# A change to a kernel

A Trainium2 kernel in raw Bass. Each change is traced through the code before it is run; then its result is given, and at the end why.

## The inputs

From the reference program:

~~~python
kernel_name = 'mk_adj_seq_d4_adj_r2_a514d2'
~~~

The reference program's inputs, by name, type and shape:

~~~text
x: float32 [64, 128, 256]
adj: float32 [64, 128, 128]
L0_gnn_Wq: float32 [256, 256]
L0_gnn_bq: float32 [256]
L0_gnn_Wk: float32 [256, 256]
L0_gnn_bk: float32 [256]
L0_gnn_Wv: float32 [256, 256]
L0_gnn_bv: float32 [256]
L0_gnn_Wo: float32 [256, 256]
L0_gnn_bo: float32 [256]
L0_gnn_gamma: float32 [256]
L0_gnn_beta: float32 [256]
L1_gnn_fc_w: float32 [256, 256]
L1_gnn_fc_b: float32 [256]
L1_gnn_q_w: float32 [1, 256]
L1_gnn_q_b: float32 [1]
L1_gnn_k_w: float32 [1, 256]
L1_gnn_k_b: float32 [1]
L2_gnn_W_q: float32 [256, 256]
L2_gnn_b_q: float32 [256]
L2_gnn_W_k: float32 [256, 256]
L2_gnn_b_k: float32 [256]
L2_gnn_W_v: float32 [256, 256]
L2_gnn_b_v: float32 [256]
L2_gnn_w_g: float32 [512]
L2_gnn_b_g: float32 []
L3_gnn_W_fc: float32 [256, 256]
L3_gnn_b_fc: float32 [256]
L3_gnn_w_q: float32 [256, 1]
L3_gnn_b_q: float32 [1]
L3_gnn_w_k: float32 [256, 1]
L3_gnn_b_k: float32 [1]
~~~

## The kernel

This version passes the check below. Parts that the changes do not touch are left out, as marked.

~~~python
from contextlib import ExitStack
import concourse.bass as bass
from concourse import mybir
FP32 = mybir.dt.float32
FP32R = mybir.dt.float32r
BF16 = mybir.dt.bfloat16
ALU = mybir.AluOpType
ACT = mybir.ActivationFunctionType
AX = mybir.AxisListType
B, N, D, H = 64, 128, 256, 8
DK = D // H
P = 128
KT = D // P
HPT = P // DK
PAIRS = B // 2
PN = 2 * N
DV = DK + 1
DX = D + 2
# ... lines 19 to 23 left out
MASKED = 1e9
LEAKY = 0.01
W_SLOTS = ["q0", "k0", "v0", "o0", "fc1", "q2", "k2", "v2", "fc3"]
B_SLOTS = ["v0", "o0", "fc1", "v2", "fc3"]
def wait(eng, sem, value):
    if isinstance(value, int) and value <= 0:
        return
    eng.wait_ge(sem, value)
def steps(eng, first, last, even_first, even_end, emit):
    for t in range(first, even_first):
        emit(t, t % 2)
    with eng.Fori(even_first, even_end - 1, 2) as t:
        emit(t, 0)
        emit(t + 1, 1)
    for t in range(even_end, last + 1):
        emit(t, t % 2)
def within(t, lo, hi):
    return not isinstance(t, int) or lo <= t < hi
def build(nc, x, adj, weights, fc_rev, qk_w, bias_cols, bias_rows, qk_b, gamma, beta, w_g, b_g, eye, out):
    ctx = ExitStack()
    with ctx:
        def sb(name, shape, dt=FP32):
            return ctx.enter_context(nc.sbuf_tensor(name, shape, dt))
        def sem(name):
            return ctx.enter_context(nc.semaphore(name))
        X = sb("X", [P, B * D])
        ADJ = sb("ADJ", [P, B * N])
        w_hi = sb("w_hi", [P, len(W_SLOTS), KT, DX], FP32R)
        w_lo = sb("w_lo", [P, len(W_SLOTS), KT, DX], FP32R)
        ident = sb("ident", [P, P])
        bcol = sb("bcol", [P, 4, KT])
        brow = sb("brow", [96, len(B_SLOTS), DX], BF16)
        ones3 = sb("ones3", [96, P], BF16)
        gamma_b = sb("gamma_b", [P, D])
        beta_b = sb("beta_b", [P, D])
        xin = sb("xin", [P, 2, 2, D])
# ... lines 60 to 66 stand in the diff
        node_b = sb("node_b", [P, 2, 2, 2])
        log_adj = sb("log_adj", [P, 2, 2, N])
        edge_b = sb("edge_b", [P, 2, 2, N])
        att = sb("att", [P, 2, H, N])
        attT = sb("attT", [P, 2, H, N])
        rsum = sb("rsum", [P, 2, H])
        onorm = sb("onorm", [P, 2, D])
        oT_hi = sb("oT_hi", [P, KT, PN], FP32R)
        oT_lo = sb("oT_lo", [P, KT, PN], FP32R)
        yres = sb("yres", [P, 2, D])
        stats = sb("stats", [P, 2, 6])
        mv = sb("mv", [P, 2, 2])
        veps = sb("veps", [P, 2, 1])
        rstd = sb("rstd", [P, 2, 1])
# ... lines 81 to 95 stand in the diff
        XO, QK, VY, PV = bank
        load_x = [sem(f"load_x{c}") for c in range(CHUNKS)]
        load_adj = [sem(f"load_adj{c}") for c in range(CHUNKS)]
# ... lines 99 to 103 left out
        prepared = sem("prepared")
# ... lines 105 to 107 left out
        Xg = X[:, :].rearrange("p (g d) -> p g d", d=D)
        Ag = ADJ[:, :].rearrange("p (g n) -> p g n", n=N)
# ... lines 110 to 130 left out
        def slot(names, name):
            return names.index(name)
        FC = [slot(W_SLOTS, "fc1"), slot(W_SLOTS, "fc3")]
        WV2 = slot(W_SLOTS, "v2")
        FB = [slot(B_SLOTS, "fc1"), slot(B_SLOTS, "fc3")]
# ... lines 136 to 145 left out
        def scalar_prep(act):
            act.dma_start(ident[:, :], eye).then_inc(load_c, 16)
            act.dma_start(fc_raw, fc_rev).then_inc(load_c, 16)
            act.dma_start(qkw, qk_w).then_inc(load_c, 16)
            act.dma_start(bcol[:, :, :], bias_cols[:, 0:4, :]).then_inc(load_c, 16)
            act.dma_start(bfc, bias_cols[:, 4:6, :]).then_inc(load_c, 16)
            act.dma_start(row_raw[:, :, 0:D], bias_rows.partition_broadcast(96)).then_inc(load_c, 16)
            act.dma_start(qkb, qk_b.partition_broadcast(96)).then_inc(load_c, 16)
            act.dma_start(gamma_b[:, :], gamma.partition_broadcast(P)).then_inc(load_c, 16)
# ... lines 155 to 160 stand in the diff
            act.wait_ge(prepared, PREPARED)
            for c in range(LATE, CHUNKS):
# ... lines 163 to 169 stand in the diff
            nc.gpsimd.memset(ln_eps[:, :], LN_EPS).then_inc(prepared, 1)
            nc.gpsimd.memset(row_raw[:, :, D:DX], 0.0).then_inc(prep_p, 1)
            nc.gpsimd.memset(ones3[:, :], 0.0).then_inc(prep_p, 1)
            pool.wait_ge(prep_p, 2)
            for r in (0, 32, 64):
                nc.gpsimd.memset(ones3[r:r + 1, :], 1.0).then_inc(prepared, 1)
        def tensor_prep(pe):
            pe.wait_ge(load_c, 11 * 16)
            for f in range(2):
                for m in range(KT):
                    for t in range(KT):
                        mm = nc.tensor.matmul(PV[:, 4 * f + 2 * m:4 * f + 2 * m + 2],
                                              fc_raw[:, f, t, m * P:(m + 1) * P], qkw[:, f, t, :],
                                              start=(t == 0), stop=(t == KT - 1))
            mm.then_inc(prep_t, 1)
            for f in range(2):
                for t in range(KT):
                    mm = nc.tensor.matmul(VY[0:96, 2 * f:2 * f + 2],
                                          bfc[:, f, t:t + 1].broadcast_to([P, 96]), qkw[:, f, t, :],
                                          start=(t == 0), stop=(t == KT - 1))
            mm.then_inc(prep_t, 1)
        def vector_prep(dve):
            dve.wait_ge(load_w, 16)
            nc.vector.tensor_copy(w_hi[:, :, :, 0:D], w_raw).then_inc(prep_v, 1)
            dve.wait_ge(prep_v, 1)
            nc.vector.tensor_tensor(w_lo[:, :, :, 0:D], w_raw,
                                    w_hi[:, :, :, 0:D].bitcast(FP32), ALU.subtract).then_inc(prepared, 1)
# ... lines 197 to 231 left out
        PREPARED = 2 + 5 + 3 + 1 + 2 + 1 + 3
        def matmul3(o, l_hi, l_lo, r_hi, r_lo, start, stop):
            nc.tensor.matmul(o, l_hi, r_hi, start=start, stop=False)
            nc.tensor.matmul(o, l_lo, r_hi, start=False, stop=False)
            return nc.tensor.matmul(o, l_hi, r_lo, start=False, stop=stop)
        def projected(o, t, j, w, b, cols, par):
            nc.tensor.matmul(o, ones3[:, :], brow[:, b, 0:cols], start=True, stop=False)
            for k in range(KT):
                mm = matmul3(o, xT_hi[:, par, k, j * N:(j + 1) * N], xT_lo[:, par, k, j * N:(j + 1) * N],
                             w_hi[:, w, k, 0:cols], w_lo[:, w, k, 0:cols], False, k == KT - 1)
            return mm
# ... lines 243 to 257 left out
        def attention(layer):
            L = f"{layer}"
# ... lines 260 to 265 left out
            q_ready, q_done = sem("q_ready" + L), sem("q_done" + L)
            k_ready, k_done_a, k_done_v = sem("k_ready" + L), sem("k_done_a" + L), sem("k_done_v" + L)
            v_ready, v_done = sem("v_ready" + L), sem("v_done" + L)
            s_ready, max_done = sem("s_ready" + L), sem("max_done" + L)
            exp_half, mul_half = sem("exp_half" + L), sem("mul_half" + L)
            at_ready, at_done = sem("at_ready" + L), sem("at_done" + L)
            pv_ready, rec_done, norm_done = sem("pv_ready" + L), sem("rec_done" + L), sem("norm_done" + L)
            adj_ready = sem("adj_ready" + L)
            ot_ready, ot_hi, ot_lo = sem("ot_ready" + L), sem("ot_hi" + L), sem("ot_lo" + L)
            y_ready, res_done, st_done = sem("y_ready" + L), sem("res_done" + L), sem("st_done" + L)
            mv_done, ve_done, rstd_done = sem("mv_done" + L), sem("ve_done" + L), sem("rstd_done" + L)
            z_done = sem("z_done" + L)
            log_done, kb_ready, edge_done = sem("log_done" + L), sem("kb_ready" + L), sem("edge_done" + L)
            sum_done = sem("sum_done" + L)
            VB = [VY, XO]
            final = xfinal[layer]
            def start(eng):
                if layer:
                    eng.wait_ge(xfinal[layer - 1], B)
                else:
                    eng.wait_ge(prepared, PREPARED)
            progs["sync"].append(lambda sp: (start(sp), stage_x(sp, layer, staged, xt_ready)))
            def pool_step(t, par):
                for j in range(2):
                    g = 2 * t + j
                    wait(nc.gpsimd, mv_done, g + 1)
                    nc.gpsimd.tensor_tensor(veps[:, j, :], mv[:, j, 1:2], ln_eps[:, :], ALU.add)\
                        .then_inc(ve_done, 1)
                    wait(nc.gpsimd, ve_done, g + 1)
                    wait(nc.gpsimd, final, g - 1)
                    nc.gpsimd.tensor_tensor(rstd[:, j, :], veps[:, j, :], mhalf[:, :], ALU.pow)\
                        .then_inc(rstd_done, 1)
            def pool_prog(pool):
                if normed:
                    start(pool)
                    steps(pool, 0, PAIRS - 1, 2, PAIRS, pool_step)
            progs["gpsimd"].append(pool_prog)
            def transpose_x(pe, i, par):
# ... lines 304 to 310 stand in the diff
                    for j in range(2):
# ... lines 312 to 317 stand in the diff
                        mm = matmul3(o_bank[:, m * PN:(m + 1) * PN],
                                     w_hi[:, w, k, m * P:(m + 1) * P], w_lo[:, w, k, m * P:(m + 1) * P],
                                     xT_hi[:, par, k, :], xT_lo[:, par, k, :], k == 0, k == KT - 1)
                mm.then_inc(ready, 1)
            def scores(pe, g, j, par):
                if normed:
                    wait(pe, exp_half, 2 * g)
                else:
                    wait(pe, sum_done, g)
# ... lines 327 to 333 stand in the diff
                wait(pe, mul_half if normed else exp_half, 2 * g + 2)
                wait(pe, at_done, g)
                for h in range(H):
                    mm = nc.tensor.transpose(AT[:, h, :], att[:, j, h, :], ident[:, :])
                mm.then_inc(at_ready, 1)
            def values(pe, g, j, par):
                wait(pe, at_done, g + 1)
                wait(pe, norm_done, g)
                for h in range(H):
                    mm = nc.tensor.matmul(PV[:, h * DV:(h + 1) * DV], attT[:, j, h, :],
                                          V[:, par, j, h, :], start=True, stop=True)
                mm.then_inc(pv_ready, 1)
            def pe_step(t, par):
                pe = nc.tensor
                a, b, bp = 2 * (t - 1), 2 * (t - 1) + 1, 2 * (t - 1) - 1
# ... lines 349 to 354 stand in the diff
                    pe.wait_ge(k_done_v, t)
                    scores(pe, a, 0, 1 - par)
# ... lines 357 to 430 stand in the diff
                nc.scalar.copy(attT[:, j, :, :], AT[:, :, :]).then_inc(at_done, 1)
            def evac_x(act, i, par):
                act.wait_ge(xt_ready, i + 1)
                wait(act, k_ready, i - 1)
# ... lines 435 to 492 stand in the diff
                evac_x(act, 0, 0)
                steps(act, 0, PAIRS + 1, 4, PAIRS - 2, act_step)
            progs["scalar"].append(act_prog)
            def head_max(dve, g, j, epar):
                dve.wait_ge(s_ready, g + 1)
                wait(dve, exp_half, 2 * (g - 1))
                src = SC[:, :, :]
                if not normed:
                    dve.wait_ge(edge_done, g + 1)
                    wait(dve, at_ready, g - 1)
                    src = att[:, j, :, :]
                    nc.vector.tensor_tensor(src, SC[:, :, :],
                                            edge_b[:, epar, j, :].unsqueeze(1).broadcast_to([P, H, N]),
                                            ALU.add).then_inc(sum_done, 1)
                    dve.wait_ge(sum_done, g + 1)
                nc.vector.tensor_reduce(negmax[:, j, :], src, AX.X, ALU.max, negate=True)\
                    .then_inc(max_done, 1)
            def edge_bias(dve, t, par):
                dve.wait_ge(kb_ready, t + 1)
                dve.wait_ge(log_done, t + 1)
                wait(dve, sum_done, 2 * (t - 1))
                for j in range(2):
                    nc.vector.scalar_tensor_tensor(edge_b[:, par, j, :], VB[j][:, 3 * N:4 * N],
                                                   node_b[:, par, j, 0:1], log_adj[:, par, j, :],
                                                   ALU.add, ALU.add).then_inc(edge_done, 1)
            def clip_adj(dve, t, par):
                wait(dve, mul_half, 4 * (t - 1))
# ... lines 520 to 533 stand in the diff
                nc.vector.reciprocal(rsum[:, j, :], o[:, :, DK]).then_inc(rec_done, 1)
                dve.wait_ge(rec_done, g + 1)
            def finish_norm(dve, g, j, pair):
                norm(dve, g, j)
                o = PV[:, 0:H * DV].rearrange("p (h d) -> p h d", h=H)
                if normed:
                    wait(dve, ot_ready, pair)
                else:
                    wait(dve, final, g - 1)
                nc.vector.tensor_tensor(onorm[:, j, :].rearrange("p (h d) -> p h d", h=H), o[:, :, 0:DK],
                                        rsum[:, j, :].unsqueeze(2).broadcast_to([P, H, DK]),
                                        ALU.mult).then_inc(norm_done, 1)
                if not normed:
                    dve.wait_ge(norm_done, g + 1)
                    xg = X[:, bass.ds(g * D, D)]
                    nc.vector.tensor_tensor(xg, onorm[:, j, :], xg, ALU.add).then_inc(final, 1)
            def low_x(dve, i, par):
# ... lines 551 to 632 stand in the diff
            w = slot(W_SLOTS, "fc" + L)
            br = slot(B_SLOTS, "fc" + L)
            staged = [sem(f"staged{L}_{p}") for p in range(2)]
            xt_ready, xt_hi, xt_lo = sem("xt_ready" + L), sem("xt_hi" + L), sem("xt_lo" + L)
            v_ready, v_done = sem("v_ready" + L), sem("v_done" + L)
            kb_ready, logit_done, leaky_done = sem("kb_ready" + L), sem("logit_done" + L), sem("leaky_done" + L)
            max_done, exp_done, mask_ready = sem("max_done" + L), sem("exp_done" + L), sem("mask_ready" + L)
            pt_ready, pt_done, pv_ready, rec_done = (sem(n + L) for n in ("pt_ready", "pt_done", "pv_ready", "rec_done"))
            final = xfinal[layer]
            VB = [QK, VY]
            KB = SC[:, 0:2, :]
            PT = AT[:, 0:2, :]
# ... lines 645 to 647 left out
            def transpose_x(pe, i, par):
                pe.wait_ge(staged[par], 8 * (i - par) + 16)
                wait(pe, xt_lo, i)
                for k in range(KT):
                    for j in range(2):
                        mm = nc.tensor.transpose(XO[:, k * PN + j * N:k * PN + (j + 1) * N],
                                                 xin[:, par, j, k * P:(k + 1) * P], ident[:, :])
# ... lines 655 to 695 stand in the diff
                wait(act, v_ready, i - 1)
                nc.scalar.copy(xT_hi[:, par, :, :], XO[:, :].rearrange("p (k n) -> p k n", k=KT))\
# ... lines 698 to 726 stand in the diff
                nc.vector.tensor_tensor(xT_lo[:, par, :, :], XO[:, :].rearrange("p (k n) -> p k n", k=KT),
# ... lines 728 to 769 stand in the diff
                sp.wait_ge(xfinal[3], 2 * i + 2)
                sp.dma_start(out[bass.ds(i * 2, 2)].rearrange("g p d -> p g d"),
                             X[:, bass.ds(i * 2 * D, 2 * D)].rearrange("p (g d) -> p g d", g=2))\
                    .then_inc(stored, 16)
            sp.wait_ge(stored, 16 * PAIRS)
# ... lines 775 to 785 left out
        def _(sp):
            for part in progs["sync"]:
                part(sp)
# ... lines 789 to 839 left out
~~~

## The check

Each version is built for the chip and then run in the instruction-level simulator with its race detector on. The run must end, and the outputs must be finite and agree with the reference within bounds. A version can fail by a data race, a semaphore race, a deadlock, NaN or inf, wrong values, a read of memory that it has not written, or a refusal by the build. The simulator fills memory that was never written with NaN and refuses most reads of bytes that still belong to an earlier tile.

## Change 1, to the kernel above

~~~diff
--- before.py
+++ after.py
@@ -60,7 +60,7 @@
         xT_hi = sb("xT_hi", [P, 2, KT, PN], FP32R)
         xT_lo = sb("xT_lo", [P, 2, KT, PN], FP32R)
         QT = sb("QT", [P, 2, KT, PN])
-        KBD = sb("KBD", [P, KT, 2, HPT, N])
+        KBD = sb("KBD", [P, 2, KT, 2, HPT, N])
         V = sb("V", [P, 2, 2, H, DV])
         negmax = sb("negmax", [P, 2, H])
         adjw = sb("adjw", [P, 2, 2, N])
@@ -81,15 +81,14 @@
         mhalf = sb("mhalf", [P, 1])
         eps_col = sb("eps_col", [P, 1])
         ln_eps = sb("ln_eps", [P, 1])
-        VX = sb("VX", [P, 2, 2, DX])
-        mbias = sb("mbias", [P, 2, N])
-        logit = sb("logit", [P, 2, N])
-        leaky = sb("leaky", [P, 2, N])
+        spare = att[:, :, :, :].rearrange("p a h n -> p (a h n)")
+        VX = spare[:, 0:4 * DX].rearrange("p (a j d) -> p a j d", a=2, j=2)
+        mbias, logit, leaky = (spare[:, 4 * DX + n * PN:4 * DX + (n + 1) * PN].rearrange("p (j n) -> p j n", j=2)
+                               for n in range(3))
+        prob, probT = attT[:, 0, 0:2, :], attT[:, 0, 2:4, :]
         nmax1 = sb("nmax1", [P, 2])
-        prob = sb("prob", [P, 2, N])
         psum1 = sb("psum1", [P, 2])
-        prec = sb("prec", [P, 2])
-        probT = sb("probT", [P, 2, N])
+        prec = sb("prec", [P, 2, 2])
         bank = [ctx.enter_context(nc.psum_tensor(f"bank{n}", [P, 512], FP32)) for n in range(4)]
         SC = ctx.enter_context(nc.psum_tensor("SC", [P, H, N], FP32))
         AT = ctx.enter_context(nc.psum_tensor("AT", [P, H, N], FP32))
@@ -155,6 +154,7 @@
             act.dma_start(beta_b[:, :], beta.partition_broadcast(P)).then_inc(load_c, 16)
             act.dma_start(wg_raw, w_g).then_inc(load_c, 16)
             act.dma_start(bg, b_g.partition_broadcast(96)).then_inc(load_c, 16)
+            nc.scalar.preload_act_table_set("natural_log_exp_and_others")
             act.wait_ge(load_c, 11 * 16)
             for s in (0, 2):
                 nc.scalar.mul(bcol[:, s, :], bcol[:, s, :], float(DK) ** -0.5).then_inc(prepared, 1)
@@ -163,7 +163,7 @@
                 act.dma_start(Xg[:, G * c:G * (c + 1), :],
                               x[G * c:G * (c + 1)].rearrange("g p d -> p g d")).then_inc(load_x[c], 16)
         def gpsimd_prep(pool):
-            nc.gpsimd.memset(KBD[:, :, :, :, :], 0.0).then_inc(prepared, 1)
+            nc.gpsimd.memset(KBD[:, :, :, :, :, :], 0.0).then_inc(prepared, 1)
             nc.gpsimd.memset(V[:, :, :, :, DK:DV], 1.0).then_inc(prepared, 1)
             nc.gpsimd.memset(mhalf[:, :], -0.5).then_inc(prepared, 1)
             nc.gpsimd.memset(eps_col[:, :], ADJ_EPS).then_inc(prepared, 1)
@@ -304,7 +304,7 @@
                 pe.wait_ge(staged[par], 8 * (i - par) + 16)
                 wait(pe, xt_lo, i)
                 if normed:
-                    wait(pe, ot_lo, i - 2)
+                    wait(pe, ot_lo, i - 3)
                 else:
                     wait(pe, edge_done, 2 * i)
                 for k in range(KT):
@@ -312,6 +312,43 @@
                         mm = nc.tensor.transpose(XO[:, k * PN + j * N:k * PN + (j + 1) * N],
                                                  xin[:, par, j, k * P:(k + 1) * P], ident[:, :])
                 mm.then_inc(xt_ready, 1)
+            def transpose_out(pe, pair):
+                pe.wait_ge(norm_done, 2 * (pair + 1))
+                wait(pe, xt_lo, pair + 4 if not isinstance(pair, int) else min(pair + 4, PAIRS))
+                for k in range(KT):
+                    for j in range(2):
+                        mm = nc.tensor.transpose(XO[:, k * PN + j * N:k * PN + (j + 1) * N],
+                                                 onorm[:, j, k * P:(k + 1) * P], ident[:, :])
+                mm.then_inc(ot_ready, 1)
+            def project_out(pe, pair):
+                pe.wait_ge(ot_hi, pair + 1)
+                pe.wait_ge(ot_lo, pair + 1)
+                wait(pe, v_done, pair + 3 if not isinstance(pair, int) else min(pair + 3, PAIRS))
+                wo = slot(W_SLOTS, "o0")
+                for j in range(2):
+                    o = VY[:, j * D:(j + 1) * D]
+                    nc.tensor.matmul(o, ones3[:, :], brow[:, slot(B_SLOTS, "o0"), 0:D], start=True, stop=False)
+                    for k in range(KT):
+                        mm = matmul3(o, oT_hi[:, k, j * N:(j + 1) * N], oT_lo[:, k, j * N:(j + 1) * N],
+                                     w_hi[:, wo, k, 0:D], w_lo[:, wo, k, 0:D], False, k == KT - 1)
+                mm.then_inc(y_ready, 1)
+            def project_v(pe, t, par):
+                if normed:
+                    wait(pe, res_done, 2 * (t - 2))
+                else:
+                    wait(pe, xt_lo, t + 1)
+                    wait(pe, edge_done, 2 * t)
+                wait(pe, v_done, t)
+                for j in range(2):
+                    o = VY[:, j * D:(j + 1) * D] if normed else VB[j][:, 0:DX]
+                    mm = projected(o, t, j, wv, bv, D if normed else DX, par)
+                mm.then_inc(v_ready, 1)
+            def spread_keys(pe, t, par):
+                pe.wait_ge(v_done, t + 1)
+                for j in range(2):
+                    mm = nc.tensor.transpose(VB[j][:, 3 * N:4 * N],
+                                             node_b[:, par, j, 1:2].broadcast_to([P, P]), ident[:, :])
+                mm.then_inc(kb_ready, 1)
             def project_t(o_bank, w, par, ready):
                 for m in range(KT):
                     for k in range(KT):
@@ -327,7 +364,7 @@
                 for m in range(KT):
                     mm = nc.tensor.matmul(SC[:, m * HPT:(m + 1) * HPT, :].rearrange("p h n -> p (h n)"),
                                           QT[:, par, m, j * N:(j + 1) * N],
-                                          KBD[:, m, j, :, :].rearrange("p h n -> p (h n)"),
+                                          KBD[:, par, m, j, :, :].rearrange("p h n -> p (h n)"),
                                           start=True, stop=True)
                 mm.then_inc(s_ready, 1)
             def transpose_att(pe, g, j):
@@ -349,6 +386,7 @@
                 proj = within(t, 0, PAIRS)
                 here = within(t, 1, PAIRS + 1)
                 last = within(t, 2, PAIRS + 2)
+                more = within(t, -1, PAIRS - 1)
                 if here:
                     pe.wait_ge(q_done, t)
                     pe.wait_ge(k_done_a, t)
@@ -357,74 +395,50 @@
                 if proj:
                     pe.wait_ge(xt_hi, t + 1)
                     pe.wait_ge(xt_lo, t + 1)
+                    wait(pe, k_done_a, t)
+                    wait(pe, k_done_v, t)
                     project_t(QK, wq, par, q_ready)
                 if last:
                     transpose_att(pe, bp, 1)
+                if normed and more:
+                    transpose_x(pe, t + 1, 1 - par)
                 if proj:
-                    if normed:
-                        wait(pe, res_done, 2 * (t - 2))
-                    else:
-                        wait(pe, edge_done, 2 * t)
-                    wait(pe, v_done, t)
-                    for j in range(2):
-                        o = VY[:, j * D:(j + 1) * D] if normed else VB[j][:, 0:DX]
-                        mm = projected(o, t, j, wv, bv, D if normed else DX, par)
-                    mm.then_inc(v_ready, 1)
-                    pe.wait_ge(q_done, t + 1)
-                    project_t(QK, wk, par, k_ready)
+                    project_v(pe, t, par)
                 if last:
                     pe.wait_ge(v_done, t - 1)
                     values(pe, bp, 1, par)
-                if proj and not normed:
-                    pe.wait_ge(v_done, t + 1)
-                    for j in range(2):
-                        mm = nc.tensor.transpose(VB[j][:, 3 * N:4 * N],
-                                                 node_b[:, par, j, 1:2].broadcast_to([P, P]), ident[:, :])
-                    mm.then_inc(kb_ready, 1)
                 if here:
                     scores(pe, b, 1, 1 - par)
-                if last and normed:
-                    pe.wait_ge(norm_done, 2 * (t - 1))
-                    wait(pe, xt_lo, t + 1 if not isinstance(t, int) else min(t + 1, PAIRS))
-                    for k in range(KT):
-                        for j in range(2):
-                            mm = nc.tensor.transpose(XO[:, k * PN + j * N:k * PN + (j + 1) * N],
-                                                     onorm[:, j, k * P:(k + 1) * P], ident[:, :])
-                    mm.then_inc(ot_ready, 1)
+                if normed and last:
+                    transpose_out(pe, t - 2)
+                if proj:
+                    if not normed:
+                        spread_keys(pe, t, par)
+                    pe.wait_ge(q_done, t + 1)
+                    project_t(QK, wk, par, k_ready)
                 if here:
                     transpose_att(pe, a, 0)
-                if last and normed:
-                    pe.wait_ge(ot_hi, t - 1)
-                    pe.wait_ge(ot_lo, t - 1)
-                    wait(pe, v_done, t + 1 if not isinstance(t, int) else min(t + 1, PAIRS))
-                    for j in range(2):
-                        o = VY[:, j * D:(j + 1) * D]
-                        nc.tensor.matmul(o, ones3[:, :], brow[:, slot(B_SLOTS, "o0"), 0:D],
-                                         start=True, stop=False)
-                        for k in range(KT):
-                            wo = slot(W_SLOTS, "o0")
-                            mm = matmul3(o, oT_hi[:, k, j * N:(j + 1) * N], oT_lo[:, k, j * N:(j + 1) * N],
-                                         w_hi[:, wo, k, 0:D], w_lo[:, wo, k, 0:D], False, k == KT - 1)
-                    mm.then_inc(y_ready, 1)
+                if not normed and more:
+                    transpose_x(pe, t + 1, 1 - par)
+                if normed and last:
+                    project_out(pe, t - 2)
                 if here:
                     pe.wait_ge(v_done, t)
                     values(pe, a, 0, 1 - par)
-                if within(t, -1, PAIRS - 1):
-                    transpose_x(pe, t + 1, 1 - par)
             def pe_prog(pe):
                 start(pe)
                 transpose_x(pe, 0, 0)
                 steps(pe, 0, PAIRS + 1, 4, PAIRS - 2, pe_step)
             progs["tensor"].append(pe_prog)
-            def exps(act, g, j):
-                act.wait_ge(max_done, g + 1)
-                wait(act, at_ready, g - 1)
+            def exps(act, g, j, hf):
+                if hf == 0:
+                    act.wait_ge(max_done, g + 1)
+                    wait(act, at_ready, g - 1)
                 src = SC[:, :, :] if normed else att[:, j, :, :]
-                for h in range(H):
+                for h in range(hf * HPT, (hf + 1) * HPT):
                     ins = nc.scalar.activation(att[:, j, h, :], src[:, h, :], ACT.Exp,
                                                bias=negmax[:, j, h:h + 1])
-                    if h % HPT == HPT - 1:
-                        ins.then_inc(exp_half, 1)
+                ins.then_inc(exp_half, 1)
             def evac_att(act, g, j):
                 act.wait_ge(at_ready, g + 1)
                 wait(act, pv_ready, g - 1)
@@ -435,58 +449,73 @@
                 wait(act, v_ready, i - 1)
                 nc.scalar.copy(xT_hi[:, par, :, :], XO[:, :].rearrange("p (k n) -> p k n", k=KT))\
                     .then_inc(xt_hi, 1)
+            def evac_q(act, t, par):
+                act.wait_ge(q_ready, t + 1)
+                wait(act, s_ready, 2 * (t - 1))
+                for m in range(KT):
+                    ins = nc.scalar.activation(QT[:, par, m, :], QK[:, m * PN:(m + 1) * PN], ACT.Identity,
+                                               bias=bcol[:, cq, m:m + 1], scale=float(DK) ** -0.5)
+                ins.then_inc(q_done, 1)
+            def evac_k(act, t, par):
+                act.wait_ge(k_ready, t + 1)
+                wait(act, s_ready, 2 * (t - 1))
+                for m in range(KT):
+                    for r in range(2):
+                        q = slice(r * DK, (r + 1) * DK)
+                        ins = nc.scalar.activation(
+                            KBD[q, par, m, :, r, :], QK[q, m * PN:(m + 1) * PN].rearrange("p (j n) -> p j n", j=2),
+                            ACT.Identity, bias=bcol[q, ck, m:m + 1])
+                ins.then_inc(k_done_a, 1)
+            def evac_v(act, t, par):
+                act.wait_ge(v_ready, t + 1)
+                wait(act, pv_ready, 2 * (t - 1))
+                if normed:
+                    nc.scalar.copy(V[:, par, :, :, 0:DK],
+                                   VY[:, :].rearrange("p (j h d) -> p j h d", j=2, h=H)).then_inc(v_done, 1)
+                    return
+                wait(act, edge_done, 2 * (t - 1))
+                for j in range(2):
+                    nc.scalar.copy(V[:, par, j, :, 0:DK], VB[j][:, 0:D].rearrange("p (h d) -> p h d", h=H))
+                    ins = nc.scalar.copy(node_b[:, par, j, :], VB[j][:, D:DX])
+                ins.then_inc(v_done, 1)
+            def log_edges(act, t, par):
+                wait(act, edge_done, 2 * (t - 1))
+                nc.scalar.activation(log_adj[:, par, :, :].rearrange("p j n -> p (j n)"),
+                                     ADJ[:, bass.ds(t * PN, PN)], ACT.Ln, bias=eps_col[:, :])\
+                    .then_inc(log_done, 1)
+            def evac_out(act, pair):
+                act.wait_ge(ot_ready, pair + 1)
+                wait(act, y_ready, pair)
+                nc.scalar.copy(oT_hi[:, :, :], XO[:, :].rearrange("p (k n) -> p k n", k=KT)).then_inc(ot_hi, 1)
             def act_step(t, par):
                 act = nc.scalar
                 a, b, bp = 2 * (t - 1), 2 * (t - 1) + 1, 2 * (t - 1) - 1
                 proj = within(t, 0, PAIRS)
                 here = within(t, 1, PAIRS + 1)
                 last = within(t, 2, PAIRS + 2)
-                if here:
-                    exps(act, a, 0)
-                if proj:
-                    act.wait_ge(q_ready, t + 1)
-                    wait(act, s_ready, 2 * (t - 1))
-                    for m in range(KT):
-                        ins = nc.scalar.activation(QT[:, par, m, :], QK[:, m * PN:(m + 1) * PN], ACT.Identity,
-                                                   bias=bcol[:, cq, m:m + 1], scale=float(DK) ** -0.5)
-                    ins.then_inc(q_done, 1)
+                more = within(t, -1, PAIRS - 1)
+                if here:
+                    exps(act, a, 0, 0)
                 if last:
                     evac_att(act, bp, 1)
+                if here:
+                    exps(act, a, 0, 1)
+                if normed and more:
+                    evac_x(act, t + 1, 1 - par)
                 if proj:
-                    act.wait_ge(v_ready, t + 1)
-                    wait(act, pv_ready, 2 * (t - 1))
-                    if normed:
-                        nc.scalar.copy(V[:, par, :, :, 0:DK],
-                                       VY[:, :].rearrange("p (j h d) -> p j h d", j=2, h=H)).then_inc(v_done, 1)
-                    else:
-                        wait(act, edge_done, 2 * (t - 1))
-                        for j in range(2):
-                            nc.scalar.copy(V[:, par, j, :, 0:DK], VB[j][:, 0:D].rearrange("p (h d) -> p h d", h=H))
-                            ins = nc.scalar.copy(node_b[:, par, j, :], VB[j][:, D:DX])
-                        ins.then_inc(v_done, 1)
-                        nc.scalar.activation(log_adj[:, par, :, :].rearrange("p j n -> p (j n)"),
-                                             ADJ[:, bass.ds(t * PN, PN)], ACT.Ln, bias=eps_col[:, :])\
-                            .then_inc(log_done, 1)
-                if last and normed:
-                    act.wait_ge(ot_ready, t - 1)
-                    wait(act, y_ready, t - 2)
-                    nc.scalar.copy(oT_hi[:, :, :], XO[:, :].rearrange("p (k n) -> p k n", k=KT))\
-                        .then_inc(ot_hi, 1)
-                if here:
+                    evac_q(act, t, par)
+                    if not normed:
+                        log_edges(act, t, par)
+                    evac_v(act, t, par)
+                if normed and last:
+                    evac_out(act, t - 2)
+                if here:
+                    exps(act, b, 1, 0)
+                    exps(act, b, 1, 1)
                     evac_att(act, a, 0)
                 if proj:
-                    act.wait_ge(k_ready, t + 1)
-                    wait(act, s_ready, 2 * t)
-                    for m in range(KT):
-                        for r in range(2):
-                            q = slice(r * DK, (r + 1) * DK)
-                            ins = nc.scalar.activation(
-                                KBD[q, m, :, r, :], QK[q, m * PN:(m + 1) * PN].rearrange("p (j n) -> p j n", j=2),
-                                ACT.Identity, bias=bcol[q, ck, m:m + 1])
-                    ins.then_inc(k_done_a, 1)
-                if here:
-                    exps(act, b, 1)
-                if within(t, -1, PAIRS - 1):
+                    evac_k(act, t, par)
+                if not normed and more:
                     evac_x(act, t + 1, 1 - par)
             def act_prog(act):
                 start(act)
@@ -520,14 +549,13 @@
                 nc.vector.tensor_scalar(adjw[:, par, :, :].rearrange("p j n -> p (j n)"),
                                         ADJ[:, bass.ds(t * PN, PN)], ADJ_MIN, None, ALU.max)\
                     .then_inc(adj_ready, 1)
-            def weigh(dve, g, j, t, par):
-                dve.wait_ge(adj_ready, t)
-                for hf in range(2):
-                    dve.wait_ge(exp_half, 2 * g + 1 + hf)
-                    part = att[:, j, hf * HPT:(hf + 1) * HPT, :]
-                    nc.vector.tensor_tensor(part, part,
-                                            adjw[:, par, j, :].unsqueeze(1).broadcast_to([P, HPT, N]),
-                                            ALU.mult).then_inc(mul_half, 1)
+            def weigh(dve, g, j, t, par, hf):
+                if hf == 0:
+                    dve.wait_ge(adj_ready, t)
+                dve.wait_ge(exp_half, 2 * g + 1 + hf)
+                part = att[:, j, hf * HPT:(hf + 1) * HPT, :]
+                nc.vector.tensor_tensor(part, part, adjw[:, par, j, :].unsqueeze(1).broadcast_to([P, HPT, N]),
+                                        ALU.mult).then_inc(mul_half, 1)
             def norm(dve, g, j):
                 dve.wait_ge(pv_ready, g + 1)
                 o = PV[:, 0:H * DV].rearrange("p (h d) -> p h d", h=H)
@@ -551,82 +579,106 @@
                 dve.wait_ge(xt_hi, i + 1)
                 nc.vector.tensor_tensor(xT_lo[:, par, :, :], XO[:, :].rearrange("p (k n) -> p k n", k=KT),
                                         xT_hi[:, par, :, :].bitcast(FP32), ALU.subtract).then_inc(xt_lo, 1)
-            def layer_norm(dve, pair):
+            def residual(dve, pair):
                 dve.wait_ge(y_ready, pair + 1)
                 for j in range(2):
                     g = 2 * pair + j
                     wait(dve, final, g - 1)
                     nc.vector.tensor_tensor(yres[:, j, :], VY[:, j * D:(j + 1) * D],
                                             X[:, bass.ds(g * D, D)], ALU.add).then_inc(res_done, 1)
+            def moments(dve, pair):
                 for j in range(2):
                     g = 2 * pair + j
                     dve.wait_ge(res_done, g + 1)
                     nc.vector.bn_stats(stats[:, j, :], yres[:, j, :]).then_inc(st_done, 1)
-                for j in range(2):
-                    g = 2 * pair + j
-                    dve.wait_ge(prepared, PREPARED)
-                    dve.wait_ge(st_done, g + 1)
-                    wait(dve, z_done, g - 1)
-                    wait(dve, ve_done, g - 1)
+            def aggregate_waits(dve, pair):
+                dve.wait_ge(st_done, 2 * pair + 2)
+                wait(dve, z_done, 2 * pair)
+                wait(dve, ve_done, 2 * pair)
+            def aggregate(dve, pair):
+                for j in range(2):
                     nc.vector.bn_aggr(mv[:, j, :], stats[:, j, :]).then_inc(mv_done, 1)
+            def center(dve, pair):
                 for j in range(2):
                     g = 2 * pair + j
                     dve.wait_ge(mv_done, g + 1)
                     nc.vector.scalar_tensor_tensor(yres[:, j, :], yres[:, j, :], mv[:, j, 0:1], gamma_b[:, :],
                                                    ALU.subtract, ALU.mult).then_inc(z_done, 1)
+            def scale_shift(dve, pair):
                 for j in range(2):
                     g = 2 * pair + j
                     dve.wait_ge(z_done, g + 1)
                     dve.wait_ge(rstd_done, g + 1)
                     nc.vector.scalar_tensor_tensor(X[:, bass.ds(g * D, D)], yres[:, j, :], rstd[:, j, :],
                                                    beta_b[:, :], ALU.mult, ALU.add).then_inc(final, 1)
+            def low_out(dve, pair):
+                dve.wait_ge(ot_hi, pair + 1)
+                nc.vector.tensor_tensor(oT_lo[:, :, :], XO[:, :].rearrange("p (k n) -> p k n", k=KT),
+                                        oT_hi[:, :, :].bitcast(FP32), ALU.subtract).then_inc(ot_lo, 1)
+            def evac_k_dve(dve, t, par):
+                dve.wait_ge(k_ready, t + 1)
+                wait(dve, s_ready, 2 * (t - 1))
+                for m in range(KT):
+                    for r in range(2, HPT):
+                        q = slice(r * DK, (r + 1) * DK)
+                        ins = nc.vector.tensor_scalar(
+                            KBD[q, par, m, :, r, :], QK[q, m * PN:(m + 1) * PN].rearrange("p (j n) -> p j n", j=2),
+                            bcol[q, ck, m:m + 1], None, ALU.add)
+                ins.then_inc(k_done_v, 1)
             def dve_step(t, par):
                 dve = nc.vector
                 a, b, bp = 2 * (t - 1), 2 * (t - 1) + 1, 2 * (t - 1) - 1
                 proj = within(t, 0, PAIRS)
                 here = within(t, 1, PAIRS + 1)
                 last = within(t, 2, PAIRS + 2)
+                older = within(t, 3, PAIRS + 3)
+                more = within(t, -1, PAIRS - 1)
                 if here:
                     head_max(dve, a, 0, 1 - par)
-                    if normed:
-                        weigh(dve, a, 0, t, 1 - par)
+                if normed:
+                    if older:
+                        moments(dve, t - 3)
+                        aggregate_waits(dve, t - 3)
+                    if here:
+                        weigh(dve, a, 0, t, 1 - par, 0)
+                    if older:
+                        aggregate(dve, t - 3)
+                        center(dve, t - 3)
+                    if here:
+                        weigh(dve, a, 0, t, 1 - par, 1)
+                    if more:
+                        low_x(dve, t + 1, 1 - par)
+                    if older:
+                        scale_shift(dve, t - 3)
+                    if proj:
+                        clip_adj(dve, t, par)
                 if last:
                     finish_norm(dve, bp, 1, t - 2)
                 if here:
                     head_max(dve, b, 1, 1 - par)
-                if last and normed:
-                    dve.wait_ge(ot_hi, t - 1)
-                    nc.vector.tensor_tensor(oT_lo[:, :, :], XO[:, :].rearrange("p (k n) -> p k n", k=KT),
-                                            oT_hi[:, :, :].bitcast(FP32), ALU.subtract).then_inc(ot_lo, 1)
-                if proj:
-                    dve.wait_ge(k_ready, t + 1)
-                    wait(dve, s_ready, 2 * t)
-                    for m in range(KT):
-                        for r in range(2, HPT):
-                            q = slice(r * DK, (r + 1) * DK)
-                            ins = nc.vector.tensor_scalar(
-                                KBD[q, m, :, r, :], QK[q, m * PN:(m + 1) * PN].rearrange("p (j n) -> p j n", j=2),
-                                bcol[q, ck, m:m + 1], None, ALU.add)
-                    ins.then_inc(k_done_v, 1)
-                if proj and normed:
-                    clip_adj(dve, t, par)
+                if normed and last:
+                    low_out(dve, t - 2)
                 if proj and not normed:
                     edge_bias(dve, t, par)
                 if here and normed:
-                    weigh(dve, b, 1, t, 1 - par)
-                if last and normed:
-                    layer_norm(dve, t - 2)
+                    weigh(dve, b, 1, t, 1 - par, 0)
+                if proj:
+                    evac_k_dve(dve, t, par)
+                if here and normed:
+                    weigh(dve, b, 1, t, 1 - par, 1)
+                if normed and last:
+                    residual(dve, t - 2)
+                if not normed and more:
+                    low_x(dve, t + 1, 1 - par)
                 if here:
                     finish_norm(dve, a, 0, t - 1)
-                if within(t, -1, PAIRS - 1):
-                    low_x(dve, t + 1, 1 - par)
             def dve_prog(dve):
                 start(dve)
                 if layer == 0:
                     for c in range(CHUNKS):
                         dve.wait_ge(load_adj[c], 16)
                 low_x(dve, 0, 0)
-                steps(dve, 0, PAIRS + 1, 4, PAIRS - 2, dve_step)
+                steps(dve, 0, PAIRS + 1 + normed, 4, PAIRS - 2, dve_step)
             progs["vector"].append(dve_prog)
         def masked_layer(layer):
             L = f"{layer}"
@@ -655,41 +707,39 @@
                 mm.then_inc(xt_ready, 1)
             def pe_step(t, par):
                 pe = nc.tensor
-                proj = within(t, 0, PAIRS)
-                last = within(t, 1, PAIRS + 1)
-                if proj:
+                if within(t, 0, PAIRS):
                     pe.wait_ge(xt_hi, t + 1)
                     pe.wait_ge(xt_lo, t + 1)
                     wait(pe, v_done, t)
                     for j in range(2):
                         mm = projected(VB[j][:, 0:DX], t, j, w, br, DX, par)
                     mm.then_inc(v_ready, 1)
-                if last:
-                    pe.wait_ge(exp_done, 2 * t)
-                    wait(pe, pt_done, t - 1)
+                if within(t, 1, PAIRS + 1):
+                    pe.wait_ge(v_done, t)
+                    wait(pe, logit_done, 2 * (t - 1))
+                    for j in range(2):
+                        mm = nc.tensor.transpose(KB[:, j, :], VX[:, 1 - par, j, D + 1:D + 2].broadcast_to([P, P]),
+                                                 ident[:, :])
+                    mm.then_inc(kb_ready, 1)
+                if within(t, 2, PAIRS + 2):
+                    pe.wait_ge(exp_done, 2 * (t - 1))
+                    wait(pe, pt_done, t - 2)
                     for j in range(2):
                         mm = nc.tensor.transpose(PT[:, j, :], prob[:, j, :], ident[:, :])
                     mm.then_inc(pt_ready, 1)
                 if within(t, 0, PAIRS - 1):
                     transpose_x(pe, t + 1, 1 - par)
-                if proj:
-                    pe.wait_ge(v_done, t + 1)
-                    wait(pe, logit_done, 2 * t)
-                    for j in range(2):
-                        mm = nc.tensor.transpose(KB[:, j, :], VX[:, par, j, D + 1:D + 2].broadcast_to([P, P]),
-                                                 ident[:, :])
-                    mm.then_inc(kb_ready, 1)
-                if last:
-                    pe.wait_ge(pt_done, t)
-                    wait(pe, final, 2 * (t - 1))
+                if within(t, 2, PAIRS + 2):
+                    pe.wait_ge(pt_done, t - 1)
+                    wait(pe, final, 2 * (t - 2))
                     for j in range(2):
                         mm = nc.tensor.matmul(PV[:, j * D:(j + 1) * D], probT[:, j, :],
-                                              VX[:, 1 - par, j, 0:D], start=True, stop=True)
+                                              VX[:, par, j, 0:D], start=True, stop=True)
                     mm.then_inc(pv_ready, 1)
             def pe_prog(pe):
                 start(pe)
                 transpose_x(pe, 0, 0)
-                steps(pe, 0, PAIRS, 2, PAIRS - 2, pe_step)
+                steps(pe, 0, PAIRS + 1, 4, PAIRS - 2, pe_step)
             progs["tensor"].append(pe_prog)
             def evac_x(act, i, par):
                 act.wait_ge(xt_ready, i + 1)
@@ -698,29 +748,29 @@
                     .then_inc(xt_hi, 1)
             def act_step(t, par):
                 act = nc.scalar
+                if within(t, 2, PAIRS + 2):
+                    act.wait_ge(pt_ready, t - 1)
+                    wait(act, pv_ready, t - 2)
+                    nc.scalar.copy(probT, PT).then_inc(pt_done, 1)
+                if within(t, 0, PAIRS - 1):
+                    evac_x(act, t + 1, 1 - par)
+                if within(t, 1, PAIRS + 1):
+                    act.wait_ge(max_done, t)
+                    wait(act, pt_ready, t - 1)
+                    wait(act, rec_done, t - 1)
+                    for j in range(2):
+                        nc.scalar.activation(prob[:, j, :], leaky[:, j, :], ACT.Exp, bias=nmax1[:, j:j + 1],
+                                             accum_out=psum1[:, j:j + 1]).then_inc(exp_done, 1)
                 if within(t, 0, PAIRS):
                     act.wait_ge(v_ready, t + 1)
                     wait(act, pv_ready, t - 1)
                     for j in range(2):
                         ins = nc.scalar.copy(VX[:, par, j, :], VB[j][:, 0:DX])
                     ins.then_inc(v_done, 1)
-                if within(t, 1, PAIRS + 1):
-                    act.wait_ge(pt_ready, t)
-                    wait(act, pv_ready, t - 1)
-                    nc.scalar.copy(probT[:, :, :], PT).then_inc(pt_done, 1)
-                if within(t, 0, PAIRS - 1):
-                    evac_x(act, t + 1, 1 - par)
-                if within(t, 0, PAIRS):
-                    act.wait_ge(max_done, t + 1)
-                    wait(act, pt_ready, t)
-                    wait(act, rec_done, t)
-                    for j in range(2):
-                        nc.scalar.activation(prob[:, j, :], leaky[:, j, :], ACT.Exp, bias=nmax1[:, j:j + 1],
-                                             accum_out=psum1[:, j:j + 1]).then_inc(exp_done, 1)
             def act_prog(act):
                 start(act)
                 evac_x(act, 0, 0)
-                steps(act, 0, PAIRS, 2, PAIRS - 2, act_step)
+                steps(act, 0, PAIRS + 1, 4, PAIRS - 2, act_step)
             progs["scalar"].append(act_prog)
             def low_x(dve, i, par):
                 dve.wait_ge(xt_hi, i + 1)
@@ -728,42 +778,40 @@
                                         xT_hi[:, par, :, :].bitcast(FP32), ALU.subtract).then_inc(xt_lo, 1)
             def dve_step(t, par):
                 dve = nc.vector
+                if within(t, 1, PAIRS + 1):
+                    wait(dve, logit_done, 2 * (t - 1))
+                    nc.vector.tensor_scalar(mbias.rearrange("p j n -> p (j n)"),
+                                            ADJ[:, bass.ds((t - 1) * PN, PN)], -1.0, MASKED, ALU.add, ALU.mult)\
+                        .then_inc(mask_ready, 1)
+                    dve.wait_ge(kb_ready, t)
+                    dve.wait_ge(mask_ready, t)
+                    wait(dve, leaky_done, t - 1)
+                    for j in range(2):
+                        nc.vector.scalar_tensor_tensor(logit[:, j, :], KB[:, j, :], VX[:, 1 - par, j, D:D + 1],
+                                                       mbias[:, j, :], ALU.add, ALU.add).then_inc(logit_done, 1)
+                    dve.wait_ge(logit_done, 2 * t)
+                    wait(dve, exp_done, 2 * (t - 1))
+                    nc.vector.scalar_tensor_tensor(leaky, logit, LEAKY, logit, ALU.mult, ALU.max)\
+                        .then_inc(leaky_done, 1)
+                    dve.wait_ge(leaky_done, t)
+                    nc.vector.tensor_reduce(nmax1[:, :], leaky, AX.X, ALU.max, negate=True).then_inc(max_done, 1)
                 if within(t, 0, PAIRS - 1):
                     low_x(dve, t + 1, 1 - par)
-                if within(t, 0, PAIRS):
-                    wait(dve, logit_done, 2 * t)
-                    nc.vector.tensor_scalar(mbias[:, :, :].rearrange("p j n -> p (j n)"),
-                                            ADJ[:, bass.ds(t * PN, PN)], -1.0, MASKED, ALU.add, ALU.mult)\
-                        .then_inc(mask_ready, 1)
-                    dve.wait_ge(kb_ready, t + 1)
-                    dve.wait_ge(mask_ready, t + 1)
-                    wait(dve, leaky_done, t)
-                    for j in range(2):
-                        nc.vector.scalar_tensor_tensor(logit[:, j, :], KB[:, j, :], VX[:, par, j, D:D + 1],
-                                                       mbias[:, j, :], ALU.add, ALU.add)\
-                            .then_inc(logit_done, 1)
-                    dve.wait_ge(logit_done, 2 * t + 2)
-                    wait(dve, exp_done, 2 * t)
-                    nc.vector.scalar_tensor_tensor(leaky[:, :, :], logit[:, :, :], LEAKY, logit[:, :, :],
-                                                   ALU.mult, ALU.max).then_inc(leaky_done, 1)
-                    dve.wait_ge(leaky_done, t + 1)
-                    nc.vector.tensor_reduce(nmax1[:, :], leaky[:, :, :], AX.X, ALU.max, negate=True)\
-                        .then_inc(max_done, 1)
                 if within(t, 1, PAIRS + 1):
-                    dve.wait_ge(pv_ready, t)
-                    dve.wait_ge(rec_done, t)
-                    for j in range(2):
-                        xg = X[:, bass.ds((2 * (t - 1) + j) * D, D)]
-                        nc.vector.scalar_tensor_tensor(xg, PV[:, j * D:(j + 1) * D], prec[:, j:j + 1], xg,
+                    dve.wait_ge(exp_done, 2 * t)
+                    wait(dve, final, 2 * (t - 2))
+                    nc.vector.reciprocal(prec[:, 1 - par, :], psum1[:, :]).then_inc(rec_done, 1)
+                if within(t, 2, PAIRS + 2):
+                    dve.wait_ge(pv_ready, t - 1)
+                    dve.wait_ge(rec_done, t - 1)
+                    for j in range(2):
+                        xg = X[:, bass.ds((2 * (t - 2) + j) * D, D)]
+                        nc.vector.scalar_tensor_tensor(xg, PV[:, j * D:(j + 1) * D], prec[:, par, j:j + 1], xg,
                                                        ALU.mult, ALU.add).then_inc(final, 1)
-                if within(t, 0, PAIRS):
-                    dve.wait_ge(exp_done, 2 * t + 2)
-                    wait(dve, final, 2 * t)
-                    nc.vector.reciprocal(prec[:, :], psum1[:, :]).then_inc(rec_done, 1)
             def dve_prog(dve):
                 start(dve)
                 low_x(dve, 0, 0)
-                steps(dve, 0, PAIRS, 2, PAIRS - 2, dve_step)
+                steps(dve, 0, PAIRS + 1, 4, PAIRS - 2, dve_step)
             progs["vector"].append(dve_prog)
         def stores(sp):
             with sp.Fori(0, PAIRS) as i:
~~~

### Trace

1. The diff in order.
 - KBD gains a parity dimension. VX, mbias, logit and leaky become views of `att`; prob and probT become views of `attT`; prec gets two slots.
 - The ACT program preloads a table set. The KBD memset covers six dimensions.
 - Attention `transpose_x` waits `ot_lo` at i-3. PE, ACT and DVE work moves into helpers in a new order over banks XO, QK, VY. `exps` and `weigh` split in halves.
 - `layer_norm` becomes six parts, most of them one trip late, and DVE runs one more trip when normed.
 - In the masked layer, keys and softmax run one trip late and values two trips late.

2. Space and views. KBD grows by 8192 bytes. VX (4128), three 1024-byte buffers, prob and probT (2048) leave, and prec adds 8, so use falls. `spare` holds 2·8·128 = 2048 floats; VX takes 4·258 = 1032 and three 256-float views end at 1800. prob uses heads 0:2 and probT heads 2:4 of `attT[:, 0]`, so they are disjoint. All are SBUF float32, legal for the PE, ACT and DVE uses. The memset pattern is one contiguous run per partition. Whether the builder merges the six dimensions is not printed.

3. Do the shared bytes meet across layers? Every masked engine starts with a wait on the previous `xfinal` at B. In layer 0 the last `final` follows `rstd_done`, `res_done`, `y_ready`, `ot_ready` and `norm_done` of all heads, which follow `pv_ready` and `at_ready`, the last reads of attT and att. In the masked layer, `final` of pair 31 follows `pv_ready` 32 and `rec_done` 32, which follow the reads of VX, prob, probT, logit and leaky. The overlay closes. Each view is written (copy, tensor_scalar, scalar_tensor_tensor, Exp) before its first read in its layer.

4. Who owns XO in the normed layer? At trip t PE issues `transpose_x(t+1)`, then `transpose_out(t-2)`. The first waits `xt_lo` t+1 and `ot_lo` t-2. At t=3 that is 4 and 1: x pair 3 and out pair 0 have left XO. The second waits `xt_lo` pair+4 = t+2, so x pair t+1 has left. At t=31 it is min(33,32)=32. At t=32 no new x exists; XO still holds out pair 29, but `project_out(29)` made PE wait `ot_lo` 30 in trip 31. That closes the tail.

5. VY in the normed layer. `project_v(t)` waits `res_done` 2(t-2), meaning the residual of pair t-3 has read VY. `project_out(t-2)` waits `v_done` t+1. At t=32 `project_out(30)` lacks a direct `res_done`, but it waits `ot_lo` 31. DVE issues `low_out(30)` after `moments(29)`, which waited `res_done` 60. No PE/DVE bank overlap follows.

6. KBD and QK. Q waits `k_done_a` and `k_done_v` t; K waits `q_done` t+1. `evac_k` writes KBD[par] after `s_ready` 2(t-1), all heads through pair t-2, the slot's former owner. Scores read `1 - par` after both k counts reach t. ACT takes partitions 0–63 and DVE 64–127, distinct quadrants, which the Trainium skill's PSUM page says may run together. The zero blocks of both slots are memset and never written afterwards.

7. Can the normed order lock? Take trip 10 (a=18, b=19, bp=17).
 - PE: scores 18, Q10, att 17, x11, V10, values 17, scores 19, out 8, K10, att 18, project_out 8, values 18.
 - ACT: half exp 18, att 17, other half, x11, q10, v10, out 8, exps 19, att 18, k10.
 - DVE: max 18, norm pair 7 with weigh 18, low x11, shift 7, clip 10, norm 17, max 19, low out 8, weigh 19 first half, K10, second half, residual 8, norm 18.
 - Crossings: low x11 needs transpose and copy x11, which need only trip 9 results. Norm 17 needs values 17, ahead of scores 19. Out 8 needs norm 17 and low x11, both earlier. Exps 19 follow out 8 and max 19. K10 needs q10. Att 18 needs weigh 18. Values 18 need copy att 18, after exps 19. Every edge points forward.

8. Delayed norm. First `older` trip is 3, pair 0, with its residual in trip 2. `aggregate_waits` for pair 7 needs `st_done` 16, `z_done` 14, `ve_done` 14: both stats ready, and old mv consumed by DVE and Pool. Residual 8 (g=16) waits `final` 15, so yres[0] of g=14 is used. Pool's rstd wait `final` g-1 depends only on an older pair. At t=34 `here`, `last`, `more`, `proj` are false and pair 31 finishes; `final` totals 64. The dropped `prepared` wait is covered by `start(dve)` in layer 0.

9. Non-normed attention, trip 10. V waits `xt_lo` 11 and `edge_done` 20, so XO is free as VB[1]. Spread waits `v_done` 11. x11 waits `edge_done` 22. DVE reaches edge bias after max 19; PE has issued scores 19 before spread; ACT has copied V before exps 19. Then K10, att 18, x11 and values 18 follow in compatible order. `log_adj` and `node_b` slots wait `edge_done` 18, `edge_b` waits `sum_done` 18: each releases pair 8. V[par] waits `pv_ready` 18, including head group 17.

10. Masked layer, trip 10. PE: V10, keys 9, prob transpose 8, x11, values 8. ACT: probT 8, x11, exps 9, VX 10. DVE: logits 9, low x11, reciprocal 9, final 8. VX[0] for 10 waits `pv_ready` 9, pair 8 multiplied. DVE's VX column read for pair 8 precedes `max_done` 10, already waited by ACT. prob waits `pt_ready` 9, psum1 waits `rec_done` 9, probT waits `pv_ready` 8. prec[1] for pair 9 waits `final` 16, pair 7 finished; final 8 reads prec[0] after `rec_done` 9. Keys wait `logit_done` 18; PV waits `final` 16. For t=33, values use pair 31, parity 1 = par. No cycle: probT 8 needs exps 8 from trip 9.

11. The table preload names a set that the Trainium skill's ScalarE page gives as holding exp and ln, with copy and identity in every set. How the builder takes its call is not printed.

12. The riskiest new access is the tail write of VY and XO without new input pairs, closed by `pe.wait_ge(ot_lo, pair + 1)` and the `res_done` wait in `moments`. The remaining doubt is the build of the memset and preload, plus the omitted prep aliases. No printed line leads to a failure, so a pass is expected.

Verdict before the run: it passes the check (chance of passing: 84 in 100).

### Result

The version passed the check.

## Why change 1 passed

A near version deadlocked:

~~~text
DeadlockException: Deadlock detected!
simulate(): machine quiescent with 18 timeline(s) still parked — deadlock:
  Core 0: PE waits for ACT, ACT waits for PE.
  The program has branches, so an instruction said to be still to come may never run.
  Core 0: PE is stuck at I-2614 (Matmult, kernel.py:734): pt_done1 (Sem177) is 0 and must be >= 1. ACT I-798 (TensorCopy, kernel.py:758) would add 1, but comes 2 instructions after I-795, where ACT is stuck; 7 more instructions would add to it.
  Core 0: ACT is stuck at I-795 (TensorCopy, kernel.py:753): pv_ready1 (Sem178) is 0 and must be >= 1. PE I-2615 (Matmult, kernel.py:734) would add 1, but comes 1 instruction after I-2614, where PE
~~~

From that version to this one (the hunks that bear on the fault; 2 others are left out):

~~~diff
--- before.py
+++ after.py
@@ -747,10 +749,4 @@
             def act_step(t, par):
                 act = nc.scalar
-                if within(t, 0, PAIRS):
-                    act.wait_ge(v_ready, t + 1)
-                    wait(act, pv_ready, t - 1)
-                    for j in range(2):
-                        ins = nc.scalar.copy(VX[:, par, j, :], VB[j][:, 0:DX])
-                    ins.then_inc(v_done, 1)
                 if within(t, 2, PAIRS + 2):
                     act.wait_ge(pt_ready, t - 1)
@@ -766,4 +762,10 @@
                         nc.scalar.activation(prob[:, j, :], leaky[:, j, :], ACT.Exp, bias=nmax1[:, j:j + 1],
                                              accum_out=psum1[:, j:j + 1]).then_inc(exp_done, 1)
+                if within(t, 0, PAIRS):
+                    act.wait_ge(v_ready, t + 1)
+                    wait(act, pv_ready, t - 1)
+                    for j in range(2):
+                        ins = nc.scalar.copy(VX[:, par, j, :], VB[j][:, 0:DX])
+                    ins.then_inc(v_done, 1)
             def act_prog(act):
                 start(act)
~~~

The place most easily broken is the masked layer's ACT queue. At trip 2 the copy `VX[:, par, j, :]` writes slot 0 again, which still holds pair 0. It must wait for pair 0's value product, through `wait(act, pv_ready, t - 1)`, here `pv_ready` 1. PE issues that product in its own trip 2, behind `pe.wait_ge(pt_done, t - 1)`. That count comes from ACT's `nc.scalar.copy(probT, PT).then_inc(pt_done, 1)` in the same ACT trip. The passing version puts the probT copy before the VX copy, so ACT supplies `pt_done` 1 before it asks for `pv_ready` 1.

The near version had the VX copy first. Its message shows ACT stuck at I-795 on `pv_ready1` at 0, with I-798, which would raise `pt_done1`, two instructions later. PE is stuck at I-2614 on `pt_done1`, one instruction before I-2615, which would raise `pv_ready1`. Moving the VX block behind the probT copy removes the cycle.

The deciding rule comes from the code and the message: a queue cannot reach an increment behind its own unmet wait. The Trainium skill calls ACT's queue strict FIFO. The two hunks left out are not printed, and the cycle in this message is explained without them.

The trace in hindsight. The forecast was right. Step 10 decided the near case: it lists ACT as "probT 8, x11, exps 9, VX 10" and counts `pv_ready` 9 for VX. Its no-cycle reason names only exps 8; it does not follow `pv_ready` 9 back through PE to `pt_done` 9, which the probT copy supplies first. Step 12 ranks the attention tail as riskiest instead.

Step 7 is false in "which need only trip 9 results": ACT's x11 copy stands behind exps 18, which wait for `max_done` 19, made in trip 10. DVE issues that maximum first, so the order still holds.

Steps 2, 11 and 12 left the memset build, the preload and the prep aliases open. The pass settles these for build and simulator, not for the chip.

To carry over. When a software pipeline is deepened on several in-order queues, trace each slot-reuse wait back to its producer, through the other engine, and check that this queue issues the increment needed there before the wait. Do it at the first trip where the wait is active, here trip 2.
